# A change to a kernel

A Trainium2 kernel in raw Bass. Each change is traced through the code before it is run; then its result is given, and at the end why.

## The inputs

From the reference program:

~~~python
kernel_name = 'mk_perceiver_d1_seqx_r4_7b1e54'
~~~

The reference program's inputs, by name, type and shape:

~~~text
x: float32 [32, 32, 256]
ctx_1024: float32 [32, 257, 256]
mask_1x1xSxS2_ik1: int32 [1, 1, 32, 257]
L0_xattn_Wq: float32 [256, 256]
L0_xattn_bq: float32 [256]
L0_xattn_Wk: float32 [256, 256]
L0_xattn_bk: float32 [256]
L0_xattn_Wv: float32 [256, 256]
L0_xattn_bv: float32 [256]
L0_xattn_Wo: float32 [256, 256]
L0_xattn_bo: float32 [256]
L0_attn_W_Q: float32 [256, 256]
L0_attn_W_K: float32 [256, 256]
L0_attn_W_V: float32 [256, 256]
L0_attn_W_O: float32 [256, 256]
L0_ffn_router_w: float32 [256, 8]
L0_ffn_w0_kernel: float32 [8, 256, 1368]
L0_ffn_w1_kernel: float32 [8, 256, 1368]
L0_ffn_wo_kernel: float32 [8, 1368, 256]
~~~

## The kernel

This version passes the check below. Parts that the changes do not touch are left out, as marked.

~~~python
from contextlib import ExitStack
import concourse.bass as bass
from concourse import mybir
F32 = mybir.dt.float32
F32R = mybir.dt.float32r
I32 = mybir.dt.int32
ALU = mybir.AluOpType
ACT = mybir.ActivationFunctionType
X = mybir.AxisListType.X
P = 128
B, S, D = 32, 32, 256
SC = 257
NH, DH = 16, 16
KH = D // P
BT = P // S
TT = B // BT
HG = P // S
G = NH // HG
E, CAP = 8, 32
HF = 1368
HT = -(-HF // P)
SL = TT * CAP
# ... lines 23 to 29 stand in the diff
    ident = np.eye(P)
    before = (p[:, None] < p[None, :])
    freq = np.float32(10000.0) ** (np.float32(-2.0) * np.arange(DH // 2, dtype=np.float32) / np.float32(DH))
    angle = (p % S).astype(np.float32)[:, None] * freq
    cos, sin = np.cos(angle), np.sin(angle)
# ... lines 35 to 42 stand in the diff
def build(nc, x, ctx_in, mask, weights, xbq, xbk, xbv, xbo, router, w0, w1, wo, table, out):
    with ExitStack() as stack:
        program(nc, stack, x, ctx_in, mask, weights, xbq, xbk, xbv, xbo, router, w0, w1, wo, table, out)
def program(nc, stack, x, ctx_in, mask, weights, xbq, xbk, xbv, xbo, router, w0, w1, wo, table, out):
    def sb(name, shape, dt=F32, scope=stack):
        return scope.enter_context(nc.sbuf_tensor(name, shape, dt))
    def f(ap):
        return ap.bitcast(F32)
    tab = sb("tab", [P, NC_])
    at = [0]
    def column(n):
        at[0] += n
# ... lines 55 to 61 stand in the diff
    WT_lo = sb("WT_lo", [P, 8, KH, D], F32R)
    x_sb = sb("x_sb", [P, TT, D])
    O_all = sb("O_all", [P, TT, D])
    stat_all = sb("stat_all", [P, TT, NH, 2])
# ... lines 66 to 69 left out
    router_sb = sb("router_sb", [P, KH, E])
    C_all = sb("C_all", [P, TT, E * CAP])
    XT_hi = sb("XT_hi", [P, KH, E, SL], F32R)
    XT_lo = sb("XT_lo", [P, KH, E, SL], F32R)
    early = ExitStack()
    mask_i = sb("mask_i", [P, SC], I32, early)
    mask_add = sb("mask_add", [P, SC], scope=early)
    QT = sb("QT", [P, KH, TT * P], scope=early)
    KLT = sb("KLT", [P, KH, B], scope=early)
    ctx_raw = sb("ctx_raw", [P, 4, KH, D], scope=early)
# ... lines 80 to 92 left out
    ctxT_hi = sb("ctxT_hi", [P, 2, KH, 2 * P], F32R, early)
    ctxT_lo = sb("ctxT_lo", [P, 2, KH, 2 * P], F32R, early)
    KT = sb("KT", [P, 2, KH, SC + 1], scope=early)
    V = sb("V", [P, 4, 2, D], scope=early)
    Qb = sb("Qb", [P, 2, KH, HG, S], scope=early)
    Sc = sb("Sc", [P, 2, G, SC + 1], scope=early)
    Pr = sb("Pr", [P, 2, G, SC + 1], scope=early)
    nmax = sb("nmax", [P, 2, G], scope=early)
    PT = sb("PT", [P, 2, 2, G, P], scope=early)
    rinv = sb("rinv", [P, NH], scope=early)
    Ot = sb("Ot", [P, D], scope=early)
    OT_hi, OT_lo = sb("OT_hi", [P, KH, P], F32R, early), sb("OT_lo", [P, KH, P], F32R, early)
    ln_bn = {w: sb("ln_bn" + w, [P, 6], scope=early) for w in "bc"}
    ln_mv = {w: sb("ln_mv" + w, [P, 2], scope=early) for w in "bc"}
    ln_r = {w: sb("ln_r" + w, [P, 1], scope=early) for w in "bc"}
    y1, y2 = sb("y1", [P, D], scope=early), sb("y2", [P, D], scope=early)
# ... lines 109 to 127 stand in the diff
    RW = 3
    W01_hi, W01_lo = sb("W01_hi", [P, RW, 2, KH, P], F32R), sb("W01_lo", [P, RW, 2, KH, P], F32R)
    act = sb("act", [P, 3, SL])
# ... lines 131 to 137 left out
    bk = [bank[:, i, :] for i in range(8)]
    names = """const_in x_in bias_in last_in router_in mask_in xbo_done
        ones_set maskb_set ln1_stats ln1_var ln1_rstd ln1_done
        first_made first_act first_dve
        ctx_turned ctx_hi ctx_lo k_made v_made k_ready kl_ready v_ready qb_ready s_made s_read
# ... lines 143 to 152 stand in the diff
    w_in = [stack.enter_context(nc.semaphore(f"w_in{i}")) for i in range(8)]
    ctx_in_sem = [stack.enter_context(nc.semaphore(f"ctx_in{i}")) for i in range(4)]
    CH = [(0, 4), (4, 8), (8, HT)]
# ... lines 156 to 167 left out
    slots = [("bias", 0)] + [("w", i) for i in range(8)] + [("xT", c) for c in range(4)] + [("q", c) for c in range(4)]
# ... lines 169 to 181 left out
    def exists(n, count):
        return not isinstance(n, int) or 0 <= n < count
    def beyond(n, least):
        return not isinstance(n, int) or n >= least
    def one(n):
        return slice(n, n + 1) if isinstance(n, int) else bass.ds(n, 1)
    def tile_of(array, t):
        return array[:, one(t), :].rearrange("p a n -> p (a n)")
# ... lines 190 to 200 left out
    def wait_freed(eng, name, e, t, ring):
        if t >= ring:
            eng.wait_ge(sm[name], HT * (e + 1) + t - ring + 1)
        else:
            before_ = max(z for z in range(HT) if z % ring == t % ring)
# ... lines 206 to 212 stand in the diff
        sp.dma_start(tab[:, :], table).then_inc(sm["const_in"], 16)
        for i in range(8):
            sp.dma_start(w_raw[:, i, :, :], weights[i].rearrange("(o p) n -> p o n", p=P)).then_inc(w_in[i], 16)
            if i == 0:
                sp.dma_start(x_sb[:, :, :], x.rearrange("(j b) s d -> (b s) j d", b=BT)).then_inc(sm["x_in"], 16)
        sp.dma_start(last_raw[:, :], ctx_in[:, SC - 1, :]).then_inc(sm["last_in"], 16)
        for h in range(HG):
            sp.dma_start(mask_i[h * S:(h + 1) * S, :], mask[0, 0]).then_inc(sm["mask_in"], 16)
        for i, vec in enumerate((xbq, xbk, xbv)):
            sp.dma_start(bias_raw[KH * i:KH * i + KH, :], vec.rearrange("(k p) -> k p", p=P)).then_inc(sm["bias_in"], 16)
        sp.dma_start(bo_row[:, :], xbo.rearrange("(a n) -> a n", a=1).broadcast_to([P, D])).then_inc(sm["bias_in"], 16)
        sp.dma_start(router_sb[:, :, :], router.rearrange("(k p) e -> p k e", p=P)).then_inc(sm["router_in"], 16)
        def load_ctx(j, first, last):
            for u in range(4):
# ... lines 227 to 229 left out
                src = ctx_in[bass.ds(b, 1), 0:2 * P, :] if not isinstance(b, int) else ctx_in[b:b + 1, 0:2 * P, :]
                sp.dma_start(ctx_raw[:, u, :, :], src.rearrange("a (t p) d -> p (a t) d", p=P)).then_inc(ctx_in_sem[u], 16)
        over_tiles(sp, load_ctx)
        def load_expert(e, first):
            for c, (t0, t1) in enumerate(CH):
# ... lines 235 to 238 left out
                for n, w in enumerate((w0, w1)):
                    src = w[bass.ds(e, 1), :, a:z] if not first else w[e:e + 1, :, a:z]
                    sp.dma_start(raw01[:, n, :, a:z], src.rearrange("a (k p) n -> p (a k) n", p=P)).then_inc(raw_in[c], 16)
                full = z // P * P
                src = wo[bass.ds(e, 1), a:full, :] if not first else wo[e:e + 1, a:full, :]
                sp.dma_start(raw2[:, t0:full // P, :], src.rearrange("a (t p) n -> p (a t) n", p=P)).then_inc(raw_in[c], 16)
                if full < z:
                    src = wo[bass.ds(e, 1), full:z, :] if not first else wo[e:e + 1, full:z, :]
                    sp.dma_start(raw2[0:z - full, HT - 1, :], src.rearrange("a p n -> p (a n)")).then_inc(raw_in[c], 16)
# ... lines 248 to 258 left out
    def _(pe):
# ... lines 260 to 377 left out
        def outputs(b, r):
# ... lines 379 to 382 left out
            made = min(b + 3, B) if isinstance(b, int) else b + 3
            pe.wait_ge(sm["v_ready"], made)
# ... lines 385 to 391 left out
        def turn_cross(t):
# ... lines 393 to 395 left out
            if beyond(t, 1):
                pe.wait_ge(sm["b_scaled"], t)
# ... lines 398 to 409 left out
        def turn_norm(t):
# ... lines 411 to 415 left out
            last.then_inc(sm["b_yT_made"], 1)
        def project_self(t, of_values):
# ... lines 418 to 425 left out
            for n, i in enumerate((6,) if of_values else (4, 5)):
# ... lines 427 to 429 left out
            last.then_inc(sm["b_v_made" if of_values else "b_qk_made"], 1)
        def turn_qk(t):
            if not exists(t, TT):
                return
            pe.wait_ge(sm["b_rope"], t + 1)
            pe.wait_ge(sm["b_v"], t + 1)
# ... lines 436 to 461 stand in the diff
        def self_outputs(t):
            if not exists(t, TT):
                return
            pe.wait_ge(sm["b_pT_act"], t + 1)
# ... lines 466 to 473 stand in the diff
                return
            pe.wait_ge(sm["b_o"], t + 1)
            for k in range(KH):
                last = pe.transpose(bk[6][:, k * P:(k + 1) * P], O2[:, k * P:(k + 1) * P], ident)
# ... lines 478 to 487 left out
        def turn_router(t):
            if not exists(t, TT):
                return
            pe.wait_ge(sm["c_y"], t + 1)
            for k in range(KH):
                last = pe.transpose(bk[6][:, k * P:(k + 1) * P], y2[:, k * P:(k + 1) * P], ident)
            last.then_inc(sm["c_yT_made"], 1)
        def logits(t):
            if not exists(t, TT):
                return
            pe.wait_ge(sm["c_yT"], t + 1)
# ... lines 499 to 518 stand in the diff
        turn_ctx(1, 1, 16)
        def step(j):
            for u in range(4):
                b = 4 * j + u
                energies(b, u, 0)
                outputs(b - 2, (u - 2) % 4)
                if u == 0:
# ... lines 526 to 533 stand in the diff
                else:
                    turn_norm(j - 1)
                    turn_self(j - 2)
                turn_ctx(b + 2, (u + 2) % 4, 16 * (j + 1 + (u + 2) // 4))
                energies(b, u, 1)
# ... lines 539 to 546 stand in the diff
                else:
                    project_self(j - 1, False)
# ... lines 549 to 560 stand in the diff
                last = pe.transpose(bk[i][:, q * P:(q + 1) * P], C_all[:, t, k * P:(k + 1) * P], ident)
            last.then_inc(sm["ct_made"], 1)
        pe.wait_ge(sm["ct_read"], 4)
        def up(e, t):
# ... lines 565 to 568 left out
            for i in range(2):
                for k in range(KH):
                    last = product3(pe, bk[3 * i + t % 3][0:w, 0:SL], W01_hi[:, t % RW, i, k, 0:w],
                                    W01_lo[:, t % RW, i, k, 0:w], XT_hi[:, k, one(e), :], XT_lo[:, k, one(e), :],
# ... lines 573 to 587 left out
        pe.sem_inc(sm["h_made"], HT)
        pe.sem_inc(sm["y_made"], HT)
# ... lines 590 to 597 left out
        pe.wait_ge(sm["y_read"], E + 1)
        pe.wait_ge(sm["y_read_act"], E + 1)
# ... lines 600 to 604 left out
    def _(ac):
        for n, (kind, i) in enumerate(slots):
            src = bk[n % 8]
# ... lines 608 to 626 left out
        def split_ctx(b, r):
# ... lines 628 to 632 left out
            ac.activation(ctxT_hi[:, r % 2, :, :], halves(bk[0]), ACT.Copy).then_inc(sm["ctx_hi"], 1)
        def keep_keys(b, r):
# ... lines 635 to 639 left out
            for t in range(KH):
                last = ac.activation(KT[:, r % 2, t, 0:2 * P], bk[1][:, t * D:(t + 1) * D], ACT.Identity,
                                     bias=bk_col[:, t:t + 1])
# ... lines 643 to 651 left out
        def exps(b, r, gs):
            if not exists(b, B):
                return
            for g in gs:
                ac.wait_ge(sm["s_read"], 4 * b + g + 1)
                if g == 0 and beyond(b, 2):
                    ac.wait_ge(sm["pt_made"], 2 * b - 2)
                    ac.wait_ge(sm["stats_moved"], b - 1)
                ac.activation(Pr[:, r % 2, g, 0:SC], Sc[:, r % 2, g, 0:SC], ACT.Exp, bias=nmax[:, r % 2, g:g + 1],
                              scale=-1.0, accum_out=Pr[:, r % 2, g, SC:SC + 1]).then_inc(sm["p_ready"], 1)
        def keep_probs(b, r):
# ... lines 663 to 665 left out
            if beyond(b, 2):
                ac.wait_ge(sm["o_made"], b - 1)
            ac.activation(PT[:, r % 2, 0, :, :], bk[5].rearrange("p (g n) -> p g n", g=G), ACT.Copy)\
              .then_inc(sm["pt0_ready"], 1)
        def keep(t, made, dst, src, ready):
# ... lines 671 to 676 stand in the diff
                return
            ac.wait_ge(sm["a_oT_made"], t + 1)
            for k in range(KH):
                last = ac.activation(OT_hi[:, k, :], bk[2][:, k * P:(k + 1) * P], ACT.Identity, bias=bv_col[:, k:k + 1])
            last.then_inc(sm["a_oT_hi"], 1)
        def self_exp(t):
            if not exists(t, TT):
                return
            ac.wait_ge(sm["b_shift"], t + 1)
            if beyond(t, 1):
                ac.wait_ge(sm["b_pT_made"], t)
            ac.activation(pr2[:, :, :, :, :], sc2[:, :, :, :, :], ACT.Exp).then_inc(sm["b_exp"], 1)
        def spread_probs(t):
            if not exists(t, TT):
                return
            ac.wait_ge(sm["diag_zero"], 1)
            ac.wait_ge(sm["b_pT_made"], t + 1)
            if beyond(t, 1):
                ac.wait_ge(sm["b_o_made"], t)
            for b in range(2):
# ... lines 697 to 715 stand in the diff
        split_ctx(1, 1)
        def step(j):
            for u in range(4):
# ... lines 719 to 725 stand in the diff
                    spread_probs(j - 2)
                elif u == 3:
                    keep(j - 1, "b_yT_made", yT_hi[:, :, :], halves(bk[2][:, 0:D]), "b_yT_hi")
                    keep(j - 2, "b_oT_made", O2T_hi[:, :, :], halves(bk[6][:, 0:D]), "b_oT_hi")
                split_ctx(b + 2, u)
# ... lines 731 to 747 stand in the diff
                ac.activation(CT[:, 2 * (i + q):2 * (i + q) + 2, :, :],
                              bk[i + q].rearrange("p (t k n) -> p t k n", t=2, k=2), ACT.Copy).then_inc(sm["ct_read"], 1)
        ac.sem_inc(sm["split_act"], HT)
        ac.sem_inc(sm["gelu_done"], HT)
        ac.sem_inc(sm["hhi_done"], HT)
        ac.sem_inc(sm["y_read_act"], 1)
        with ac.Fori(0, 2) as half_:
            for q in range(4):
                e = 4 * half_ + q
                for t in range(HT + 1):
                    if t < HT:
# ... lines 759 to 761 left out
                        ac.activation(W01_hi[:, t % RW, :, :, 0:w].rearrange("p i k n -> p (i k) n"),
                                      raw01[:, :, :, t * P:t * P + w].rearrange("p i k n -> p (i k) n"), ACT.Copy)\
                          .then_inc(sm["split_act"], 1)
                    if t >= 1:
# ... lines 766 to 773 left out
                        ac.activation(hid_hi[0:w, tt % 3, :], hid[0:w, tt % 3, :], ACT.Copy).then_inc(sm["hhi_done"], 1)
# ... lines 775 to 780 left out
    def _(ve):
# ... lines 782 to 784 left out
        ve.tensor_scalar(mask_add[:, :], mask_i[:, :], 0.0, MASKED * 4.0, ALU.is_equal, ALU.mult).then_inc(sm["maskb_set"], 1)
# ... lines 786 to 792 left out
        ve.tensor_scalar(mv[:, :, 1], mv[:, :, 1], EPS, None, ALU.add).then_inc(sm["ln1_var"], 1)
# ... lines 794 to 798 left out
        for n, (kind, i) in enumerate(slots):
# ... lines 800 to 802 left out
            src = bk[n % 8]
# ... lines 804 to 807 left out
            if kind == "lastT":
                hi, lo = (z[:, :, :, :].rearrange("p k b s -> p (k b) s") for z in (lastT_hi, lastT_lo))
                src = src[:, 0:KH * B].unsqueeze(2).broadcast_to([P, KH * B, S])
            else:
                src = src.rearrange("p (k n) -> p k n", k=KH)
            ve.tensor_tensor(lo, src, f(hi), ALU.subtract).then_inc(sm["first_dve"], 1)
# ... lines 814 to 821 left out
        def maxima(b, r, pair):
# ... lines 823 to 825 left out
            for q in range(2):
# ... lines 827 to 829 left out
                ve.sem_inc(sm["turns_ve"], 1)
                ve.tensor_tensor_reduce(Sc[:, r % 2, g, 0:SC], bk[3 + q][:, 0:SC], mask_add[:, :], -0.25, 3e38,
                                        ALU.add, ALU.min, nmax[:, r % 2, g:g + 1]).then_inc(sm["s_read"], 1)
# ... lines 833 to 835 left out
        def keep_outputs(b, r):
# ... lines 837 to 840 left out
            for h in range(HG):
                src = bk[7][h * S:(h + 1) * S, 0:D].rearrange("p (g h d) -> p g h d", g=G, h=HG)[:, :, h, :]
# ... lines 843 to 858 left out
        def invert_sums(t):
            if not exists(t, TT):
                return
            ve.wait_ge(sm["stats_moved"], BT * t + BT)
            if beyond(t, 1):
                ve.wait_ge(sm["a_norm"], t)
            ve.sem_inc(sm["turns_ve"], 1)
            ve.reciprocal(rinv[:, :], stat_all[:, one(t), :, 1].rearrange("p a h -> p (a h)")).then_inc(sm["a_inv"], 1)
        def split_cross(t):
# ... lines 868 to 870 left out
            for k in range(KH):
                last = ve.scalar_tensor_tensor(out=OT_lo[:, k, :], in0=bk[2][:, k * P:(k + 1) * P], scalar=bv_col[:, k:k + 1],
                                               in1=f(OT_hi[:, k, :]), op0=ALU.add, op1=ALU.subtract)
            last.then_inc(sm["a_oT_lo"], 1)
        def add_and_norm(t, made, src, who, dst):
            if not exists(t, TT):
                return
            ve.wait_ge(sm[made], t + 1)
            added = ("a_x1", "b_x2")[who == "c"]
            ve.tensor_tensor(tile_of(x_sb, t), src, tile_of(x_sb, t), ALU.add).then_inc(sm[added], 1)
            ve.wait_ge(sm[added], t + 1)
            if beyond(t, 1):
                ve.wait_ge(sm[who + "_y"], t)
            ve.sem_inc(sm["turns_ve"], 1)
            ve.bn_stats(ln_bn[who][:, :], tile_of(x_sb, t)).then_inc(sm[who + "_bn"], 1)
            ve.wait_ge(sm[who + "_bn"], t + 1)
            ve.sem_inc(sm["turns_ve"], 1)
            ve.bn_aggr(ln_mv[who][:, :], ln_bn[who][:, :]).then_inc(sm[who + "_mv"], 1)
            ve.wait_ge(sm[who + "_mv"], t + 1)
# ... lines 890 to 896 stand in the diff
            if not exists(t, TT):
                return
            ve.wait_ge(sm[hi_done], t + 1)
            ve.tensor_tensor(lo, src, f(hi), ALU.subtract).then_inc(sm[ready], 1)
        def rotate(t):
# ... lines 902 to 904 left out
            if beyond(t, 1):
                ve.wait_ge(sm["b_qkT_made"], t)
            pq = bk[2].rearrange("p (h d) -> p h d", d=DH)
            turned = qk[:, :].rearrange("p (h d) -> p h d", d=DH)
            ve.tensor_tensor(turned, pq, cos16.unsqueeze(1).broadcast_to([P, 2 * NH, DH]), ALU.mult).then_inc(sm["b_cos"], 1)
            ve.tensor_tensor(qk_s[:, :, 0::2], pq[:, :, 1::2], nsin8.unsqueeze(1).broadcast_to([P, 2 * NH, DH // 2]),
                             ALU.mult)
            ve.tensor_tensor(qk_s[:, :, 1::2], pq[:, :, 0::2], sin8.unsqueeze(1).broadcast_to([P, 2 * NH, DH // 2]),
                             ALU.mult).then_inc(sm["b_sin"], 1)
        def spread_queries(t):
            if not exists(t, TT):
                return
            ve.wait_ge(sm["b_kT"], t + 1)
            if beyond(t, 1):
                ve.wait_ge(sm["b_s_made"], t)
            ve.tensor_tensor(qTb[:, :, :, :, :].rearrange("p k b h s -> p (k b) h s"),
                             bk[2][:, 0:D].rearrange("p (kb s) -> p kb s", s=S).unsqueeze(2).broadcast_to([P, KH * BT, HG, S]),
                             block.unsqueeze(1).unsqueeze(3).broadcast_to([P, KH * BT, HG, S]), ALU.mult)\
              .then_inc(sm["b_qT"], 1)
        flat = lambda t: t[:, :, :, :, :].rearrange("p a g b s -> p (a g b) s")
        def shift_scores(t):
            if not exists(t, TT):
                return
# ... lines 928 to 936 stand in the diff
            ve.tensor_tensor(flat(sc2), flat(sc2), mx2[:, :].unsqueeze(2).broadcast_to([P, NH, S]), ALU.subtract)\
              .then_inc(sm["b_shift"], 1)
# ... lines 939 to 951 stand in the diff
            ve.wait_ge(sm["diag_zero"], 1)
            ve.wait_ge(sm["b_pT_made"], t + 1)
            if beyond(t, 1):
                ve.wait_ge(sm["b_o_made"], t)
            for b in range(2, BT):
# ... lines 957 to 1015 stand in the diff
        def step(j):
            for u in range(4):
                b = 4 * j + u
                maxima(b, u, 0)
# ... lines 1020 to 1026 stand in the diff
                elif u == 3:
                    low_parts(j - 1, "b_yT_hi", yT_lo[:, :, :], halves(bk[2][:, 0:D]), yT_hi[:, :, :], "b_yT_lo")
                    low_parts(j - 2, "b_oT_hi", O2T_lo[:, :, :], halves(bk[6][:, 0:D]), O2T_hi[:, :, :], "b_oT_lo")
                split_ctx(b + 2, u)
# ... lines 1031 to 1049 stand in the diff
        ve.sem_inc(sm["hlo_done"], HT)
        ve.sem_inc(sm["y_read"], 1)
        with ve.Fori(0, 2) as half_:
            for q in range(4):
                e = 4 * half_ + q
                for t in range(HT + 1):
                    if t < HT:
# ... lines 1057 to 1060 left out
                        ve.tensor_tensor(W01_lo[:, t % RW, :, :, 0:w].rearrange("p i k n -> p (i k) n"),
                                         raw01[:, :, :, t * P:t * P + w].rearrange("p i k n -> p (i k) n"),
                                         f(W01_hi[:, t % RW, :, :, 0:w]).rearrange("p i k n -> p (i k) n"), ALU.subtract)\
# ... lines 1064 to 1077 left out
                for g in range(4):
                    dst = Y[q * CAP:(q + 1) * CAP, 4 + g, one(half_), :].rearrange("p a n -> p (a n)")
                    last = ve.tensor_copy(dst, bk[7][g * CAP:(g + 1) * CAP, 0:D])
                last.then_inc(sm["y_read"], 1)
        for j in range(TT):
# ... lines 1083 to 1085 left out
            ve.tensor_tensor(fin[:, j % 4, :], bk[j][:, 0:D], x_sb[:, j, :], ALU.add).then_inc(sm["fin_done"], 1)
    @block_.gpsimd
    def _(po):
        po.wait_ge(sm["ones_set"], 1)
        po.wait_ge(sm["ln1_var"], 1)
        po.tensor_tensor(rstd[:, :], mv[:, :, 1], half[:, :], ALU.pow).then_inc(sm["ln1_rstd"], 1)
        po.wait_ge(sm["const_in"], 16)
        po.wait_ge(sm["bias_in"], 64)
        po.wait_ge(sm["ln1_done"], TT)
        for j in range(TT):
# ... lines 1096 to 1102 stand in the diff
            if beyond(b, 2):
                po.wait_ge(sm["s_made"], 2 * b - 2)
            for_b = slice(b * S, (b + 1) * S) if isinstance(b, int) else bass.ds(b * S, S)
            po.tensor_tensor(Qb[:, r % 2, :, :, :], QT[:, :, for_b].unsqueeze(2).broadcast_to([P, KH, HG, S]),
                             block.unsqueeze(1).unsqueeze(3).broadcast_to([P, KH, HG, S]), ALU.mult)\
              .then_inc(sm["qb_ready"], 1)
            po.tensor_copy(KT[:, r % 2, :, 2 * P:SC], KLT[:, :, one(b)]).then_inc(sm["kl_ready"], 1)
        def by_head(ap):
            return ap.rearrange("p (h d) -> p h d", d=DH)
        def finish_cross(t):
            if not exists(t, TT):
                return
            if beyond(t, 1):
                po.wait_ge(sm["a_oT_made"], t)
            po.wait_ge(sm["a_inv"], t + 1)
            prob = stat_all[:, one(t), :, 0].rearrange("p a h -> p (a h)")
            po.tensor_tensor(by_head(Ot[:, :]), by_head(tile_of(VL_all, t)), prob.unsqueeze(2).broadcast_to([P, NH, DH]),
                             ALU.mult).then_inc(sm["a_last"], 1)
            po.wait_ge(sm["o_read"], BT * t + BT)
            po.wait_ge(sm["a_last"], t + 1)
            po.tensor_tensor(Ot[:, :], Ot[:, :], tile_of(O_all, t), ALU.add).then_inc(sm["a_add"], 1)
            po.wait_ge(sm["a_add"], t + 1)
            po.tensor_tensor(by_head(Ot[:, :]), by_head(Ot[:, :]), rinv[:, :].unsqueeze(2).broadcast_to([P, NH, DH]),
                             ALU.mult).then_inc(sm["a_norm"], 1)
        def rotate(t):
            if not exists(t, TT):
                return
            po.wait_ge(sm["b_cos"], t + 1)
            po.wait_ge(sm["b_sin"], t + 1)
            po.tensor_tensor(qk[:, :], qk[:, :], qk_s[:, :, :].rearrange("p h d -> p (h d)"), ALU.add).then_inc(sm["b_rope"], 1)
        def power(t, who):
            if not exists(t, TT):
# ... lines 1135 to 1140 stand in the diff
            for u in range(4):
                spread(4 * j + u + 1, (u + 1) % 4)
                if u == 1:
                    finish_cross(j - 1)
                elif u == 2:
                    power(j - 1, "b")
# ... lines 1147 to 1153 stand in the diff
            for q in range(4):
                e = 4 * half_ + q
                for t in range(HT):
                    w = width(t)
                    split_ready(po, e, t)
                    wait_freed(po, "y_made", e, t, RW)
                    po.sem_inc(sm["turns_po"], 1)
                    po.tensor_copy(W2_hi[0:w, t % RW, :], raw2[0:w, t, :]).then_inc(sm["hi2"], 1)
                    po.wait_ge(sm["hi2"], HT * e + t + 1)
                    po.tensor_tensor(W2_lo[0:w, t % RW, :], raw2[0:w, t, :], f(W2_hi[0:w, t % RW, :]), ALU.subtract)\
# ... lines 1164 to 1185 left out
~~~

## The check

Each version is built for the chip and then run in the instruction-level simulator with its race detector on. The run must end, and the outputs must be finite and agree with the reference within bounds. A version can fail by a data race, a semaphore race, a deadlock, NaN or inf, wrong values, a read of memory that it has not written, or a refusal by the build. The simulator fills memory that was never written with NaN and refuses most reads of bytes that still belong to an earlier tile. The race detector takes semaphore waits and drains, with what follows from them, as order. Queue order serves between TensorE's matmuls and transposes, except in the row-tile case below; on another engine it does not order a compute instruction's write after an earlier compute instruction's read, whatever the distance. It also counts as data races, when nothing orders them, two engines on one PSUM bank and 32-partition quadrant, reads included; two matmuls from different row tiles of one tiling mode into one bank and quadrant; and two Pool instructions in which different Q7 cores both read or both write the same 16 partitions, the cores being counted from each operand's start partition. A wait on an engine's compute instruction covers its earlier compute instructions. Most reads of SBUF or PSUM bytes last written under another tensor's name are refused, padding included.

## Change 1, to the kernel above

~~~diff
--- before.py
+++ after.py
@@ -23,7 +23,7 @@
 SP_ = SL // P
 EPS = 1e-5
 MASKED = -1e20
-NC_ = 128 + 128 + 16 + 8 + 8 + 32 + 4 + 8 + 32
+NC_ = 128 + 128 + 16 + 8 + 8 + 32 + 4 + 8 + 8 + 256
 def constants():
     import numpy as np
     p = np.arange(P)
@@ -35,8 +35,9 @@
     causal = np.where(np.arange(S)[None, :] <= (p % S)[:, None], 0.0, -1e30)
     block = (p % 64)[:, None] // DH == np.arange(HG)
     expert = np.broadcast_to(np.arange(E) - E, (P, E))
-    slot = np.broadcast_to(np.arange(CAP), (P, CAP))
-    parts = [ident, before, np.repeat(cos, 2, 1), sin, -sin, causal, block, expert, slot]
+    first_slot = np.broadcast_to(CAP * np.arange(E), (P, E))
+    slot = np.broadcast_to(np.arange(E * CAP), (P, E * CAP))
+    parts = [ident, before, np.repeat(cos, 2, 1), sin, -sin, causal, block, expert, first_slot, slot]
     table = np.concatenate([np.asarray(t, np.float32) for t in parts], 1)
     assert table.shape == (P, NC_)
     return table
@@ -55,7 +56,7 @@
         return tab[:, at[0] - n:at[0]]
     ident, before = column(P), column(P)
     cos16, sin8, nsin8 = column(DH), column(DH // 2), column(DH // 2)
-    causal, block, expert_no, slot_no = column(S), column(HG), column(E), column(CAP)
+    causal, block, expert_no, first_slot, slot_no = column(S), column(HG), column(E), column(E), column(E * CAP)
     ones = sb("ones", [P, P])
     half = sb("half", [P, TT])
     WT_hi = sb("WT_hi", [P, 8, KH, D], F32R)
@@ -109,19 +110,27 @@
     yT_hi, yT_lo = sb("yT_hi", [P, KH, P], F32R, early), sb("yT_lo", [P, KH, P], F32R, early)
     qk_s = sb("qk_s", [P, 2 * NH, DH], scope=early)
     qk = sb("qk", [P, 2 * D], scope=early)
-    Vs = sb("Vs", [P, D], scope=early)
+    Vs = sb("Vs", [P, NH, DH + 1], scope=early)
     kT = sb("kT", [P, KH, P], scope=early)
     qTb = sb("qTb", [P, KH, BT, HG, S], scope=early)
     sc2 = sb("sc2", [P, 2, 2, BT, S], scope=early)
     pr2 = sb("pr2", [P, 2, 2, BT, S], scope=early)
-    mx2, sum2, inv2 = (sb(n, [P, NH], scope=early) for n in ("mx2", "sum2", "inv2"))
+    mx2, inv2 = (sb(n, [P, NH], scope=early) for n in ("mx2", "inv2"))
     PTd = sb("PTd", [P, G, HG, BT, S], scope=early)
     O2 = sb("O2", [P, D], scope=early)
     O2T_hi, O2T_lo = sb("O2T_hi", [P, KH, P], F32R, early), sb("O2T_lo", [P, KH, P], F32R, early)
     yTf = sb("yTf", [P, KH, P], scope=early)
-    rt = sb("rt", [P, 16, E], scope=early)
-    eq1, eq2 = sb("eq1", [P, E, CAP], scope=early), sb("eq2", [P, E, CAP], scope=early)
-    disp = sb("disp", [P, E * CAP], scope=early)
+    lg, gates, eq_, pick, rest = (sb(n, [P, TT, E], scope=early) for n in ("lg", "gates", "eq", "pick", "rest"))
+    chosen = sb("chosen", [P, 2, TT, E], scope=early)
+    weighted = sb("weighted", [P, TT, E], scope=early)
+    counted = sb("counted", [P, TT, E], scope=early)
+    pos = sb("pos", [P, 2, TT, E], scope=early)
+    over = sb("over", [P, 2, TT, E], scope=early)
+    rmax, rsum, rinv_, lowest = (sb(n, [P, TT], scope=early) for n in ("rmax", "rsum", "rinv_", "lowest"))
+    gate = sb("gate", [P, 2, TT], scope=early)
+    slot_of = sb("slot_of", [P, 2, TT], scope=early)
+    second = sb("second", [P, 2, E * CAP], scope=early)
+    disp = sb("disp", [P, 2, E * CAP], scope=early)
     early.close()
     raw01 = sb("raw01", [P, 2, KH, HF])
     raw2 = sb("raw2", [P, HT, D])
@@ -143,10 +152,10 @@
         p_ready sums_ready pt_made pt0_ready pt1_ready o_made o_read stats_moved
         a_inv a_last a_add a_norm a_oT_made a_oT_hi a_oT_lo a_wo_made a_x1
         b_bn b_mv b_var b_r b_y b_yT_made b_yT_hi b_yT_lo b_qk_made b_v_made b_cos b_sin b_rope b_v
-        b_qkT_made b_kT b_qT b_s0_made b_s_made b_scaled b_max b_shift b_exp b_sum b_inv b_p b_pT_made b_pT_act b_pT_dve b_o_made b_o
+        b_qkT_made b_kT b_qT b_s_made b_scaled b_max b_shift b_exp b_inv b_pT_made b_pT_act b_pT_dve b_o_made b_o
         b_oT_made b_oT_hi b_oT_lo b_wo_made b_x2
-        c_bn c_mv c_var c_r c_y c_yT_made c_yT c_logits_made c_dve c_exp c_m12 c_pos_made c_c c_disp
-        c_x_made c_x_hi c_x_lo diag_zero
+        c_bn c_mv c_var c_r c_y c_yT_made c_yT c_logits_made c_lg c_kept r_dve r_exp r_chosen r_pos_made r_slots r_first r_both r_disp
+        r_x_made r_x_hi r_x_lo diag_zero
         split_act split_dve split_pool h_made gelu_done h_done hhi_done hlo_done y_made y_read
         y_read_act ct_made ct_read comb_made fin_done out_done hi2 turns_ve turns_po""".split()
     sm = {n: stack.enter_context(nc.semaphore(n)) for n in names}
@@ -206,7 +215,6 @@
             eng.wait_ge(sm[name], HT * e + before_ + 1)
     def done(e, t):
         return HT * (e + 1) + t + 1
-    NCD = 23
     block_ = stack.enter_context(nc.Block())
     @block_.sync
     def _(sp):
@@ -436,26 +444,24 @@
             for i in range(4):
                 last = pe.transpose(bk[2][:, i * P:(i + 1) * P], qk[:, i * P:(i + 1) * P], ident)
             last.then_inc(sm["b_qkT_made"], 1)
-        def scores(t, gp):
-            if not exists(t, TT):
-                return
-            if gp == 0:
-                pe.wait_ge(sm["b_kT"], t + 1)
-                pe.wait_ge(sm["b_qT"], t + 1)
-            else:
-                pe.wait_ge(sm["b_s0_made"], t + 1)
+        def scores(t):
+            if not exists(t, TT):
+                return
+            pe.wait_ge(sm["b_kT"], t + 1)
+            pe.wait_ge(sm["b_qT"], t + 1)
+            if beyond(t, 1):
+                pe.wait_ge(sm["c_lg"], t)
             for gh in range(2):
                 for b in range(BT):
-                    at_ = ((gp * 2 + gh) * BT + b) * S
-                    last = pe.matmul(bk[2][:, at_:at_ + S], qTb[64 * gp:64 * gp + 64, gh, b, :, :],
-                                     kT[64 * gp:64 * gp + 64, gh, b * S:(b + 1) * S], start=True, stop=True)
-            last.then_inc(sm[("b_s0_made", "b_s_made")[gp]], 1)
+                    for gp in range(2):
+                        at_ = (gh * BT + b) * S
+                        last = pe.matmul(bk[2 + 4 * gp][:, at_:at_ + S], qTb[64 * gp:64 * gp + 64, gh, b, :, :],
+                                         kT[64 * gp:64 * gp + 64, gh, b * S:(b + 1) * S], start=True, stop=True)
+            last.then_inc(sm["b_s_made"], 1)
         def turn_self_probs(t):
             if not exists(t, TT):
                 return
-            pe.wait_ge(sm["b_p"], t + 1)
-            if beyond(t, 1):
-                pe.wait_ge(sm["c_x_lo"], t)
+            pe.wait_ge(sm["b_exp"], t + 1)
             for g in range(G):
                 last = pe.transpose(bk[6][:, g * P:(g + 1) * P], pr2[:, g % 2, g // 2, :, :], ident)
             last.then_inc(sm["b_pT_made"], 1)
@@ -466,8 +472,8 @@
             pe.wait_ge(sm["b_pT_dve"], t + 1)
             for g in range(G):
                 for h in range(HG):
-                    c = (g * HG + h) * DH
-                    last = pe.matmul(bk[6][:, c:c + DH], PTd[:, g, h, :, :], Vs[:, c:c + DH], start=True, stop=True)
+                    c = (g * HG + h) * (DH + 1)
+                    last = pe.matmul(bk[6][:, c:c + DH + 1], PTd[:, g, h, :, :], Vs[:, g * HG + h, :], start=True, stop=True)
             last.then_inc(sm["b_o_made"], 1)
         def turn_self(t):
             if not exists(t, TT):
@@ -499,20 +505,6 @@
             for k in range(KH):
                 last = pe.matmul(bk[6][:, 0:E], yTf[:, k, :], router_sb[:, k, :], start=k == 0, stop=k == KH - 1)
             last.then_inc(sm["c_logits_made"], 1)
-        def positions(t):
-            if not exists(t, TT):
-                return
-            pe.wait_ge(sm["c_m12"], t + 1)
-            pe.matmul(bk[6][:, 0:2 * E], before, rt[:, 10:12, :], start=True, stop=True)
-            pe.matmul(bk[6][:, 2 * E:3 * E], ones[:, :], rt[:, 10, :], start=True, stop=True)\
-              .then_inc(sm["c_pos_made"], 1)
-        def dispatch(t):
-            if not exists(t, TT):
-                return
-            pe.wait_ge(sm["c_disp"], t + 1)
-            for m in range(KH):
-                last = pe.matmul(bk[6][:, m * D:(m + 1) * D], y2[:, m * P:(m + 1) * P], disp[:, :], start=True, stop=True)
-            last.then_inc(sm["c_x_made"], 1)
         turn_ctx(0, 0, 16)
         keys(0, 0)
         values(0, 0)
@@ -526,8 +518,7 @@
                     project_self(j - 2, True)
                     turn_router(j - 3)
                 elif u == 1:
-                    scores(j - 2, 0)
-                    positions(j - 3)
+                    scores(j - 2)
                 elif u == 2:
                     turn_cross(j - 1)
                     turn_self_probs(j - 2)
@@ -539,8 +530,6 @@
                 if u == 0:
                     turn_qk(j - 2)
                     logits(j - 3)
-                elif u == 1:
-                    scores(j - 2, 1)
                 elif u == 2:
                     project_cross(j - 1)
                     self_outputs(j - 2)
@@ -549,12 +538,21 @@
                     project_out(j - 2)
                 keys(b + 1, (u + 1) % 4)
                 turn_probs(b - 1, (u - 1) % 4, 0)
-                if u == 1:
-                    dispatch(j - 3)
                 values(b + 1, (u + 1) % 4)
                 turn_probs(b - 1, (u - 1) % 4, 1)
         pipeline(step)(pe)
-        pe.wait_ge(sm["c_x_lo"], TT)
+        pe.wait_ge(sm["r_chosen"], 1)
+        pe.matmul(bk[0][:, 0:2 * TT * E], before, chosen[:, :, :, :], start=True, stop=True)
+        pe.matmul(bk[0][:, 2 * TT * E:3 * TT * E], ones[:, :], chosen[:, 0, :, :], start=True, stop=True)\
+          .then_inc(sm["r_pos_made"], 1)
+        pe.wait_ge(sm["c_kept"], TT)
+        for t in range(TT):
+            pe.wait_ge(sm["r_disp"], t + 1)
+            for m in range(KH):
+                last = pe.matmul(bk[(t + 1) % 8][:, m * D:(m + 1) * D], O_all[:, t, m * P:(m + 1) * P], disp[:, t % 2, :],
+                                 start=True, stop=True)
+            last.then_inc(sm["r_x_made"], 1)
+        pe.wait_ge(sm["r_x_lo"], TT)
         for i in range(4):
             for q in range(4):
                 t, k = 2 * i + q // 2, q % 2
@@ -671,6 +669,8 @@
             if not exists(t, TT):
                 return
             ac.wait_ge(sm[made], t + 1)
+            if made == "b_v_made" and beyond(t, 1):
+                ac.wait_ge(sm["b_o_made"], t)
             ac.activation(dst, src, ACT.Copy).then_inc(sm[ready], 1)
         def split_cross(t):
             if not exists(t, TT):
@@ -697,19 +697,6 @@
                 last = ac.activation(PTd[b * S:(b + 1) * S, :, :, b, :].rearrange("p g h s -> p (g h) s"),
                                      bk[6][b * S:(b + 1) * S, :].rearrange("p (gh s) -> p gh s", s=S), ACT.Copy)
             last.then_inc(sm["b_pT_act"], 1)
-        def router_exp(t):
-            if not exists(t, TT):
-                return
-            ac.wait_ge(sm["c_dve"], NCD * t + 1)
-            ac.activation(rt[:, 1, :], bk[6][:, 0:E], ACT.Exp, bias=rt[:, 0, 0:1], accum_out=rt[:, 0, 1:2])\
-              .then_inc(sm["c_exp"], 1)
-        def keep_inputs(t):
-            if not exists(t, TT):
-                return
-            ac.wait_ge(sm["c_x_made"], t + 1)
-            cols = slice(t * CAP, (t + 1) * CAP) if isinstance(t, int) else bass.ds(t * CAP, CAP)
-            ac.activation(XT_hi[:, :, :, cols], bk[6].rearrange("p (k e c) -> p k e c", k=KH, e=E), ACT.Copy)\
-              .then_inc(sm["c_x_hi"], 1)
         split_ctx(0, 0)
         keep_keys(0, 0)
         keep_values(0, 0)
@@ -719,7 +706,8 @@
                 b = 4 * j + u
                 exps(b, u, (0, 1))
                 if u == 0:
-                    keep(j - 2, "b_v_made", Vs[:, :], bk[2][:, 0:D], "b_v")
+                    keep(j - 2, "b_v_made", Vs[:, :, 0:DH],
+                         bk[2][:, 0:D].rearrange("p (h d) -> p h d", d=DH), "b_v")
                     keep(j - 3, "c_yT_made", yTf[:, :, :], halves(bk[6][:, 0:D]), "c_yT")
                 elif u == 2:
                     split_cross(j - 1)
@@ -731,17 +719,20 @@
                 exps(b, u, (2, 3))
                 if u == 0:
                     keep(j - 2, "b_qkT_made", kT[:, :, :], halves(bk[2][:, D:2 * D]), "b_kT")
-                    router_exp(j - 3)
+                    if exists(j - 3, TT):
+                        keep(j - 3, "c_logits_made", tile_of(lg, j - 3), bk[6][:, 0:E], "c_lg")
                 elif u == 1:
                     self_exp(j - 2)
-                elif u == 2:
-                    keep(j - 2, "b_o_made", O2[:, :], bk[6][:, 0:D], "b_o")
                 keep_keys(b + 1, (u + 1) % 4)
                 keep_probs(b - 1, (u - 1) % 4)
-                if u == 1:
-                    keep_inputs(j - 3)
                 keep_values(b + 1, (u + 1) % 4)
         pipeline(step)(ac)
+        ac.wait_ge(sm["r_dve"], 2)
+        ac.activation(eq_[:, :, :], rest[:, :, :], ACT.Exp).then_inc(sm["r_exp"], 1)
+        for t in range(TT):
+            ac.wait_ge(sm["r_x_made"], t + 1)
+            ac.activation(XT_hi[:, :, :, t * CAP:(t + 1) * CAP],
+                          bk[(t + 1) % 8].rearrange("p (k e c) -> p k e c", k=KH, e=E), ACT.Copy).then_inc(sm["r_x_hi"], 1)
         for i in range(0, 4, 2):
             ac.wait_ge(sm["ct_made"], i + 2)
             for q in range(2):
@@ -890,7 +881,7 @@
             ve.tensor_scalar(ln_mv[who][:, 1:2], ln_mv[who][:, 1:2], EPS, None, ALU.add).then_inc(sm[who + "_var"], 1)
             ve.wait_ge(sm[who + "_r"], t + 1)
             if beyond(t, 1):
-                ve.wait_ge(sm["b_yT_made" if who == "b" else "c_x_made"], t)
+                ve.wait_ge(sm["b_yT_made" if who == "b" else "c_kept"], t)
             ve.tensor_scalar(dst, tile_of(x_sb, t), ln_mv[who][:, 0:1], ln_r[who][:, 0:1], ALU.subtract, ALU.mult)\
               .then_inc(sm[who + "_y"], 1)
         def low_parts(t, hi_done, lo, src, hi, ready):
@@ -928,9 +919,12 @@
             ve.wait_ge(sm["b_s_made"], t + 1)
             if beyond(t, 1):
                 ve.wait_ge(sm["b_exp"], t)
-            ve.scalar_tensor_tensor(out=flat(sc2), in0=bk[2].rearrange("p (q s) -> p q s", s=S), scalar=0.25,
-                                    in1=causal.unsqueeze(1).broadcast_to([P, NH, S]), op0=ALU.mult, op1=ALU.add)\
-              .then_inc(sm["b_scaled"], 1)
+            for gp in range(2):
+                last = ve.scalar_tensor_tensor(
+                    out=sc2[:, gp, :, :, :].rearrange("p g b s -> p (g b) s"),
+                    in0=bk[2 + 4 * gp][:, 0:2 * BT * S].rearrange("p (q s) -> p q s", s=S), scalar=0.25,
+                    in1=causal.unsqueeze(1).broadcast_to([P, 2 * BT, S]), op0=ALU.mult, op1=ALU.add)
+            last.then_inc(sm["b_scaled"], 1)
             ve.wait_ge(sm["b_scaled"], t + 1)
             ve.tensor_reduce(mx2[:, :], flat(sc2), X, ALU.max).then_inc(sm["b_max"], 1)
             ve.wait_ge(sm["b_max"], t + 1)
@@ -939,13 +933,12 @@
         def normalise(t):
             if not exists(t, TT):
                 return
-            ve.wait_ge(sm["b_exp"], t + 1)
-            ve.tensor_reduce(sum2[:, :], flat(pr2), X, ALU.add).then_inc(sm["b_sum"], 1)
-            ve.wait_ge(sm["b_sum"], t + 1)
-            ve.reciprocal(inv2[:, :], sum2[:, :]).then_inc(sm["b_inv"], 1)
+            ve.wait_ge(sm["b_o_made"], t + 1)
+            sums = bk[6][:, 0:NH * (DH + 1)].rearrange("p (h d) -> p h d", d=DH + 1)
+            ve.reciprocal(inv2[:, :], sums[:, :, DH]).then_inc(sm["b_inv"], 1)
             ve.wait_ge(sm["b_inv"], t + 1)
-            ve.tensor_tensor(flat(pr2), flat(pr2), inv2[:, :].unsqueeze(2).broadcast_to([P, NH, S]), ALU.mult)\
-              .then_inc(sm["b_p"], 1)
+            ve.tensor_tensor(O2[:, :].rearrange("p (h d) -> p h d", d=DH), sums[:, :, 0:DH],
+                             inv2[:, :].unsqueeze(2).broadcast_to([P, NH, DH]), ALU.mult).then_inc(sm["b_o"], 1)
         def spread_probs(t):
             if not exists(t, TT):
                 return
@@ -957,59 +950,6 @@
                 last = ve.tensor_copy(PTd[b * S:(b + 1) * S, :, :, b, :].rearrange("p g h s -> p (g h) s"),
                                       bk[6][b * S:(b + 1) * S, :].rearrange("p (gh s) -> p gh s", s=S))
             last.then_inc(sm["b_pT_dve"], 1)
-        count = [0]
-        def chain(t, ins):
-            ins.then_inc(sm["c_dve"], 1)
-            count[0] += 1
-            ve.wait_ge(sm["c_dve"], NCD * t + count[0])
-        def choose(t):
-            if not exists(t, TT):
-                return
-            count[0] = 0
-            ve.wait_ge(sm["c_logits_made"], t + 1)
-            chain(t, ve.tensor_reduce(rt[:, 0, 0:1], bk[6][:, 0:E], X, ALU.max, negate=True))
-            ve.wait_ge(sm["c_exp"], t + 1)
-            chain(t, ve.reciprocal(rt[:, 0, 2:3], rt[:, 0, 1:2]))
-            chain(t, ve.tensor_scalar(rt[:, 2, :], rt[:, 1, :], rt[:, 0, 2:3], None, ALU.mult))
-            for k, (src, one_hot, gate) in enumerate(((2, 10, 3), (7, 11, 4))):
-                chain(t, ve.tensor_reduce(rt[:, 0, gate:gate + 1], rt[:, src, :], X, ALU.max))
-                chain(t, ve.tensor_scalar(rt[:, 5, :], rt[:, src, :], rt[:, 0, gate:gate + 1], None, ALU.is_equal))
-                chain(t, ve.tensor_tensor(rt[:, 6, :], rt[:, 5, :], expert_no, ALU.mult))
-                chain(t, ve.tensor_reduce(rt[:, 0, 5:6], rt[:, 6, :], X, ALU.min))
-                chain(t, ve.tensor_scalar(rt[:, one_hot, :], expert_no, rt[:, 0, 5:6], None, ALU.is_equal))
-                if k == 0:
-                    chain(t, ve.tensor_scalar(rt[:, 8, :], rt[:, 10, :], -1.0, 1.0, ALU.mult, ALU.add))
-                    chain(t, ve.tensor_tensor(rt[:, 7, :], rt[:, 2, :], rt[:, 8, :], ALU.mult))
-            chain(t, ve.tensor_scalar(rt[:, 12, :], rt[:, 10, :], rt[:, 0, 3:4], None, ALU.mult))
-            ve.tensor_scalar(rt[:, 13, :], rt[:, 11, :], rt[:, 0, 4:5], None, ALU.mult).then_inc(sm["c_m12"], 1)
-            ve.wait_ge(sm["c_m12"], t + 1)
-        def combine_weights(t):
-            if not exists(t, TT):
-                return
-            ve.wait_ge(sm["c_pos_made"], t + 1)
-            chain(t, ve.tensor_scalar(rt[:, 14, :], bk[6][:, 2 * E:3 * E], float(CAP), None, ALU.min))
-            chain(t, ve.tensor_tensor(rt[:, 15, :], bk[6][:, E:2 * E], rt[:, 14, :], ALU.add))
-            slot_b = slot_no.unsqueeze(1).broadcast_to([P, E, CAP])
-            wide = lambda a: a.unsqueeze(2).broadcast_to([P, E, CAP])
-            chain(t, ve.tensor_tensor(eq1[:, :, :], slot_b, wide(bk[6][:, 0:E]), ALU.is_equal))
-            chain(t, ve.tensor_tensor(eq1[:, :, :], eq1[:, :, :], wide(rt[:, 12, :]), ALU.mult))
-            chain(t, ve.tensor_tensor(eq2[:, :, :], slot_b, wide(rt[:, 15, :]), ALU.is_equal))
-            chain(t, ve.tensor_tensor(eq2[:, :, :], eq2[:, :, :], wide(rt[:, 13, :]), ALU.mult))
-            chain(t, ve.tensor_tensor(tile_of(C_all, t), eq1[:, :, :].rearrange("p e c -> p (e c)"),
-                                      eq2[:, :, :].rearrange("p e c -> p (e c)"), ALU.add))
-            assert count[0] == NCD, count[0]
-            if beyond(t, 1):
-                ve.wait_ge(sm["c_x_made"], t)
-            ve.tensor_scalar(disp[:, :], tile_of(C_all, t), 0.0, None, ALU.not_equal).then_inc(sm["c_disp"], 1)
-        def keep_inputs(t):
-            if not exists(t, TT):
-                return
-            ve.wait_ge(sm["c_x_hi"], t + 1)
-            cols = slice(t * CAP, (t + 1) * CAP) if isinstance(t, int) else bass.ds(t * CAP, CAP)
-            for k in range(KH):
-                last = ve.tensor_tensor(XT_lo[:, k, :, cols], bk[6][:, k * D:(k + 1) * D].rearrange("p (e c) -> p e c", e=E),
-                                        f(XT_hi[:, k, :, cols]), ALU.subtract)
-            last.then_inc(sm["c_x_lo"], 1)
         split_ctx(0, 0)
         split_ctx(1, 1)
         ve.wait_ge(sm["maskb_set"], 1)
@@ -1020,7 +960,6 @@
                 keep_outputs(b - 2, (u - 2) % 4)
                 if u == 1:
                     invert_sums(j - 1)
-                    combine_weights(j - 3)
                 elif u == 2:
                     split_cross(j - 1)
                     spread_probs(j - 2)
@@ -1031,19 +970,73 @@
                 maxima(b, u, 1)
                 if u == 0:
                     spread_queries(j - 2)
-                    choose(j - 3)
                 elif u == 1:
                     shift_scores(j - 2)
-                    keep_inputs(j - 3)
                 elif u == 2:
+                    normalise(j - 2)
                     add_and_norm(j - 1, "a_wo_made", bk[2][:, 0:D], "b", y1[:, :])
                 else:
                     rotate(j - 1)
                     add_and_norm(j - 2, "b_wo_made", bk[6][:, 0:D], "c", y2[:, :])
                 keep_probs(b - 1, (u - 1) % 4)
-                if u == 1:
-                    normalise(j - 2)
         pipeline(step)(ve)
+        count = [0]
+        def chain(ins):
+            ins.then_inc(sm["r_dve"], 1)
+            count[0] += 1
+            ve.wait_ge(sm["r_dve"], count[0])
+        per_expert = lambda a: a.unsqueeze(2).broadcast_to([P, TT, E])
+        per_tile = lambda a: a.unsqueeze(1).broadcast_to([P, TT, E])
+        ve.wait_ge(sm["c_lg"], TT)
+        chain(ve.tensor_reduce(rmax[:, :], lg[:, :, :], X, ALU.max))
+        chain(ve.tensor_tensor(rest[:, :, :], lg[:, :, :], per_expert(rmax[:, :]), ALU.subtract))
+        ve.wait_ge(sm["r_exp"], 1)
+        chain(ve.tensor_reduce(rsum[:, :], eq_[:, :, :], X, ALU.add))
+        chain(ve.reciprocal(rinv_[:, :], rsum[:, :]))
+        chain(ve.tensor_tensor(gates[:, :, :], eq_[:, :, :], per_expert(rinv_[:, :]), ALU.mult))
+        for k, src in enumerate((gates, rest)):
+            chain(ve.tensor_reduce(gate[:, k, :], src[:, :, :], X, ALU.max))
+            chain(ve.tensor_tensor(eq_[:, :, :], src[:, :, :], per_expert(gate[:, k, :]), ALU.is_equal))
+            chain(ve.tensor_tensor(pick[:, :, :], eq_[:, :, :], per_tile(expert_no), ALU.mult))
+            chain(ve.tensor_reduce(lowest[:, :], pick[:, :, :], X, ALU.min))
+            chain(ve.tensor_tensor(chosen[:, k, :, :], per_tile(expert_no), per_expert(lowest[:, :]), ALU.is_equal))
+            if k == 0:
+                chain(ve.tensor_tensor(weighted[:, :, :], chosen[:, 0, :, :], gates[:, :, :], ALU.mult))
+                chain(ve.tensor_tensor(rest[:, :, :], gates[:, :, :], weighted[:, :, :], ALU.subtract))
+        ve.sem_inc(sm["r_chosen"], 1)
+        ve.wait_ge(sm["r_pos_made"], 1)
+        n = TT * E
+        bank_pos = bk[0][:, 0:3 * n].rearrange("p (w t e) -> p w t e", w=3, t=TT)
+        chain(ve.tensor_scalar(counted[:, :, :], bank_pos[:, 2], float(CAP), None, ALU.min))
+        ve.tensor_copy(pos[:, 0, :, :], bank_pos[:, 0])
+        chain(ve.tensor_tensor(pos[:, 1, :, :], bank_pos[:, 1], counted[:, :, :], ALU.add))
+        chain(ve.tensor_scalar(over[:, :, :, :], pos[:, :, :, :], float(CAP), 1e4, ALU.is_ge, ALU.mult))
+        chain(ve.tensor_tensor(over[:, :, :, :], over[:, :, :, :], pos[:, :, :, :], ALU.add))
+        flat2 = lambda a: a[:, :, :, :].rearrange("p w t e -> p (w t) e")
+        chain(ve.tensor_tensor(flat2(over), flat2(over), first_slot.unsqueeze(1).broadcast_to([P, 2 * TT, E]), ALU.add))
+        chain(ve.tensor_tensor(over[:, :, :, :], over[:, :, :, :], chosen[:, :, :, :], ALU.mult))
+        chain(ve.tensor_reduce(slot_of[:, :, :].rearrange("p w t -> p (w t)"), flat2(over), X, ALU.add))
+        for t in range(TT + 3):
+            if t < TT:
+                ve.tensor_scalar(C_all[:, t, :], slot_no, slot_of[:, 0, t:t + 1], gate[:, 0, t:t + 1], ALU.is_equal, ALU.mult)
+                if t >= 2:
+                    ve.wait_ge(sm["r_both"], t - 1)
+                ve.tensor_scalar(second[:, t % 2, :], slot_no, slot_of[:, 1, t:t + 1], gate[:, 1, t:t + 1],
+                                 ALU.is_equal, ALU.mult).then_inc(sm["r_first"], 1)
+            if 1 <= t < TT + 1:
+                ve.wait_ge(sm["r_both"], t)
+                if t >= 3:
+                    ve.wait_ge(sm["r_x_made"], t - 2)
+                ve.tensor_scalar(disp[:, (t - 1) % 2, :], C_all[:, t - 1, :], 0.0, None, ALU.not_equal)\
+                  .then_inc(sm["r_disp"], 1)
+            if t >= 3:
+                i = t - 3
+                ve.wait_ge(sm["r_x_hi"], i + 1)
+                for k in range(KH):
+                    last = ve.tensor_tensor(XT_lo[:, k, :, i * CAP:(i + 1) * CAP],
+                                            bk[(i + 1) % 8][:, k * D:(k + 1) * D].rearrange("p (e c) -> p e c", e=E),
+                                            f(XT_hi[:, k, :, i * CAP:(i + 1) * CAP]), ALU.subtract)
+                last.then_inc(sm["r_x_lo"], 1)
         ve.wait_ge(sm["ct_read"], 4)
         ve.sem_inc(sm["split_dve"], HT)
         ve.sem_inc(sm["h_done"], HT)
@@ -1096,7 +1089,8 @@
             po.tensor_tensor(x_sb[:, j, :], x_sb[:, j, :], bo_row[:, :], ALU.add).then_inc(sm["xbo_done"], 1)
         po.wait_ge(sm["first_act"], NS)
         po.wait_ge(sm["first_dve"], sum(by_dve))
-        po.memset(PTd[:, :, :, :, :], 0.0).then_inc(sm["diag_zero"], 1)
+        po.memset(PTd[:, :, :, :, :], 0.0)
+        po.memset(Vs[:, :, DH:DH + 1], 1.0).then_inc(sm["diag_zero"], 1)
         def spread(b, r):
             if not exists(b, B):
                 return
@@ -1135,6 +1129,12 @@
                 return
             po.wait_ge(sm[who + "_var"], t + 1)
             po.tensor_tensor(ln_r[who][:, :], ln_mv[who][:, 1:2], half[:, 0:1], ALU.pow).then_inc(sm[who + "_r"], 1)
+        def keep_normed(t):
+            if not exists(t, TT):
+                return
+            po.wait_ge(sm["c_y"], t + 1)
+            po.sem_inc(sm["turns_po"], 1)
+            po.tensor_copy(tile_of(O_all, t), y2[:, :]).then_inc(sm["c_kept"], 1)
         spread(0, 0)
         po.wait_ge(sm["xbo_done"], TT)
         def step(j):
@@ -1147,7 +1147,11 @@
                 elif u == 3:
                     rotate(j - 1)
                     power(j - 2, "c")
+                    keep_normed(j - 2)
         pipeline(step)(po)
+        for t in range(TT):
+            po.wait_ge(sm["r_first"], t + 1)
+            po.tensor_tensor(C_all[:, t, :], C_all[:, t, :], second[:, t % 2, :], ALU.add).then_inc(sm["r_both"], 1)
         po.wait_ge(sm["ct_made"], 4)
         po.sem_inc(sm["split_pool"], HT)
         with po.Fori(0, 2) as half_:
~~~

### Trace

1. Inventory, in diff order.
   - Table: NC_ goes from 364 to 596 columns; `first_slot` (8) is added and `slot_no` becomes 256 wide.
   - `Vs` becomes [P,16,17]. `sum2`, `rt`, `eq1`, `eq2` go; whole-run router buffers come, with `second` and `disp` double.
   - Semaphores: `c_dve`, `c_x_*` and others go; `c_lg`, `c_kept` and `r_*` come.
   - PE: `scores` runs once, into banks 2 and 6. `self_outputs` makes 17 columns per head. `positions` and `dispatch` move after the pipeline, to bank 0 and banks 1..7,0.
   - ACT: `keep` gains a wait, logits go to `lg`, and `router_exp` and `keep_inputs` become a tail.
   - DVE: `y2` waits `c_kept`, `shift_scores` reads two banks, `normalise` reads bank 6, and there is a router tail.
   - Pool: a `Vs` memset, `keep_normed` into `O_all`, and the C_all adds.

2. Table. 128+128+16+8+8+32+4+8+8+256 = 596, and `parts` has that order and those widths. `column` follows the same order. Shapes agree.

3. Space. Printed lifetime tensors: tab 2384, ones and half 544, WT 32768, x_sb and O_all 16384, stat_all 1024, router 64, C_all 8192, XT 32768; 94128 bytes. Printed early tensors: 100112 up to `yTf`, then 7680 of router buffers, so 107792. The sum is 201920 against about 208 KiB usable. `VL_all` is unprinted; at [P,TT,D] it takes 8192, leaving about 2,700 for small items. The growth is 5024 bytes. Lines 66 to 69 and 80 to 92 are left out, so the total cannot be completed; it fits as far as it shows.

4. Do the two row tiles of `scores` meet in one bank? gp 0 reads partitions 0..63 and writes bank 2; gp 1 reads 64..127 and writes bank 6, each 256 columns. The Trainium skill's PSUM page makes different row tiles in one bank at the same time an error. Here `bk[2 + 4 * gp]` keeps them apart, so dropping `b_s0_made` costs nothing.

5. Is bank 6 free for scores(j-2)? At u=0 PE writes the logits of j-3 there, and ACT copies them with `c_lg`. `pe.wait_ge(sm["c_lg"], t)` with t=j-2 asks for tile j-3 exactly. ACT's copy needs only logits, issued earlier on PE, so there is no cycle. `turn_self_probs` waits `b_exp`, which follows `b_shift` and `b_scaled`, hence DVE's reads of both banks. Bank 2's next writer, turn_cross(j-1), waits `b_scaled` ≥ j-1, which is tile j-2.

6. Layout: old column ((gp*2+gh)*4+b)*32 becomes (gh*4+b)*32 in the bank of gp, and the destination is `sc2[:, gp]`. Head order is kept.

7. Softmax sum. Column 16 of each head in `Vs` must hold 1. Pool memsets it and `diag_zero` comes on that second memset; both `spread_probs` functions wait for it, and PE waits on them. ACT writes only 0:DH, so the ones stay. Output columns end at 16*17 = 272, inside bank 6. `normalise` divides by column DH in head order, and the diagonal score keeps the sum positive.

8. Does ACT overwrite `Vs` while PE reads? The new `b_o_made` ≥ t wait closes it; self_outputs(j-3) ran one step earlier. `O2` is now written by DVE after `b_o_made` t+1, a PE increment later than the previous `turn_self`. `pr2` is rewritten after `b_pT_made`.

9. DVE at u=2 waits in `normalise` for self_outputs(j-2). PE needs `split_cross` and `spread_probs`, both in DVE's first half of u=2. No circular wait.

10. `y2`: `c_x_made` used to cover PE's router transpose too, while `c_kept` covers only Pool's copy. Is PE's read of tile j-3 still covered? DVE first waits `b_wo_made` ≥ j-1, from project_out(j-2) at step j u=3; turn_router(j-3) was issued at u=0 of that step on PE. A wait on PE's later instruction covers it.

11. `O_all` is reused. Pool's last attention read of tile j-2 is the `a_add` operation at step j-1, which Pool waits on itself. Its `o_read` wait also orders DVE's writes to the tile. keep_normed(j-2) comes a step later. Eight tiles give `c_kept` = 8, which PE waits for. Pool's `c_y` wait needs project_out and power(j-2,"c"), both issued before.

12. Router tail: `lg` is complete at `c_lg` = 8. ACT waits `r_dve` ≥ 2, the subtraction, with one incrementing engine. Exp fills `eq_` before `r_exp`. Each dependent DVE operation goes through `chain`. The pos-0 copy has no increment, but the next chained operation's wait covers it.

13. Bank 0: PE writes 192 columns after `r_chosen`. DVE's sequencer increment follows its `r_dve` wait, and DVE waited `r_exp`, so earlier PSUM reads on DVE and ACT are done. The second matmul's start clears bits, not data.

14. Slots: expert 3, position 5 gives 3*32+5 = 101. Position 32 gives at least 10032, matching no column. The second choice adds min(count, 32) as before. Gates come from the same maxima, so C_all agrees.

15. Tail loop. t=0: `r_first`=1. t=1: DVE waits `r_both` 1, writes disp[0], `r_disp`=1. t=2: second[0] is rewritten after `r_both` 1. t=3: disp[0] again after `r_x_made` 1, then XT_lo tile 0 after `r_x_hi` 1. t=10: tile 7, bank 0, whose position data were consumed long before. C_all is read for `disp` only after Pool's add. No count goes unmet.

16. Overlay: raw01 and raw2 share the early space. The first load's wait is in left-out lines 248 to 258. PE's `ct_made` follows `r_x_lo` = 8, which covers DVE, ACT and Pool in the new tail. The same kind of gap concerns bytes under the `Vs` memset, whose neighbours at lines 80 to 92 are unseen.

17. Forecast: the riskiest new access is PE's write of bank 6 in `scores`, closed by the `c_lg` wait and the separate banks. Nothing printed fails; residual risk is space and unseen overlays. A pass is expected.

Verdict before the run: it passes the check (chance of passing: 82 in 100).

### Result

The version deadlocked.

~~~text
DeadlockException: Deadlock detected!
simulate(): machine quiescent with 8 timeline(s) still parked — deadlock:
  Core 0: ACT waits for PE, PE waits for ACT.
  The program has branches, so an instruction said to be still to come may never run.
  Core 0: ACT is stuck at I-3894 (EventSemaphore, just before kernel.py:639): k_made (Sem119) is 6 and must be >= 7. PE I-791 (Matmult, kernel.py:171) would add 1, but comes 25 instructions after I-764, where PE is stuck; 13 more instructions would add to it.
  Core 0: PE is stuck at I-764 (EventSemaphore, just before kernel.py:169): b_yT_hi (Sem150) is 0 and must be >= 1. ACT I-3936 (Activation, kernel.py:674) would add 1, but comes 26 instructions after I-3894, where ACT is stuck; 4 more instructions would add to it.
  Core 0: PL is stuck at I-7283 (TensorTensor, kernel.py:1131): b_var (Sem146) is 0 and must be >= 1. DVE I-5340 (TensorScalarPtr, kernel.py:881) would add 1, but comes 27 instructions after I-5304, where DVE is stuck; 4 more instructions would add to it.
  Core 0: DVE is stuck at I-5304 (EventSemaphore, just before kernel.py:849): pt_made (Sem129) is 8 and must be >= 10. PE I-797 (Matmult, kernel.py:384) would add 1, but comes 30 instructions after I-764, where PE is stuck; 31 more instructions would add to it.
  Core 0: SP is stuck at I-7915 (FusedRegOps, just before kernel.py:239): ctx_turned (Sem116) is 8 and must be >= 9. PE I-842 (Matmult, kernel.py:328) would add 1, but comes 67 instructions after I-764, where PE is stuck; 11 more i
~~~

## Trying a fix

ACT waits for k_made 7, the keys of batch 6, which keep_keys(b + 1) asks for at b = 5: step 1, u = 1. PE is stuck before those keys on b_yT_hi ≥ 1. ACT supplies that count by keep(j - 1, "b_yT_made", ...) only at u == 3, 26 instructions past its own stop. So PE runs project_self(0, False) at u = 1. Change 1 deleted `elif u == 1:` with scores(j - 2, 1), and the chain's final `else:` now takes u = 1 as well as u = 3. DVE (pt_made 8 of 10) and Pool (b_var) queue behind PE; the SP line is cut. A repair must confine project_self and project_out to u == 3. The printed chains on ACT, DVE and Pool show no other such `else:`.

~~~diff
--- before.py
+++ after.py
@@ -534,5 +534,5 @@
                     project_cross(j - 1)
                     self_outputs(j - 2)
-                else:
+                elif u == 3:
                     project_self(j - 1, False)
                     project_out(j - 2)
~~~

With `elif u == 3:` PE reaches keys(6) at u = 1 without asking for b_yT_hi, and project_self and project_out each run once per tile, so their counts match again. No wait, count or byte is added. The run stopped in step 1, so the two-bank scores, the sums in bank 6, the reuse of O_all and the router tail are still untried. Recounted, their waits close; unseen overlays keep some doubt, and a pass is expected. Chance of passing: 86 in 100.

The patched version passed the check.

The run confirms that the new condition removes the deadlock and that the rest of change 1 passes the check; the patched version was not run on a chip. The patch cures the fault, adds no order and gives up no part of the change. The forecast's "project_self and project_out each run once per tile" is false for `project_self`: it also runs as `project_self(j - 2, True)`, so twice per tile, once in each form.

## Why change 1 failed

The rule comes from the code and the message: a wait cannot pass if its increment depends on work later on the same queue. Here the increment needs `turn_norm(j - 1)`, which PE issues at u = 3. Before the change, `elif u == 1:` with `scores(j - 2, 1)` took u = 1, so the `else:` meant u = 3 alone.

A chip would hang too. The semaphore dependency is the program's own, and the Trainium skill's page on debugging hangs lists unsatisfiable waits as a cause.

The trace in hindsight. No step ran each value of u through the second-half branch chain of PE; steps 9 and 10 only used single calls from it. Step 1 reduced the edit to "`scores` runs once". It never noted that `-                elif u == 1:` / `-                    scores(j - 2, 1)` stood before an `else`, so the calls at each u were taken as unchanged.

The diff prints the remaining `elif u == 2:`, and the kernel prints `else:` with `project_self(j - 1, False)`. Running u = 0, 1, 2, 3 through that chain shows the extra call.

Step 5 is false in calling turn_cross(j-1) the next writer of bank 2: `project_self`, whose product `rotate` reads from `bk[2]`, would come first. Step 10 places project_out(j-2) only at u = 3, but in the failing version it is also issued at u = 1. The "No circular wait" of step 9 looked only at u = 2, and the "No count goes unmet" of step 15 covers only the tail. Step 17's "Nothing printed fails" is false, since the printed chain and its `else` body already show the extra call. The space growth of step 3, 5024 bytes, recounts correctly.

To carry over. When a change deletes an `elif` from a chain that ends in `else`, run every value of the selector through the new chain and check each newly reached call's waits against where their increments are issued.
